# A change to a kernel

A Trainium2 kernel in Tile. Each change is traced through the code before it is run; then its result is given, and at the end why.

## The kernel

This version passes the check below. Parts that the changes do not touch are left out, as marked.

~~~python
from contextlib import ExitStack
import concourse.bass as bass
import concourse.tile as tile
from concourse import mybir
from concourse.masks import make_identity
from concourse._compat import with_exitstack
F32 = mybir.dt.float32
I32 = mybir.dt.int32
AF = mybir.ActivationFunctionType
ALU = mybir.AluOpType
AX = mybir.AxisListType
PSUM = bass.MemoryType.PSUM
P = 128
NEG = -1.0e30
EPS = 1e-5
@with_exitstack
def kernel_body(ctx: ExitStack, tc: tile.TileContext, a: dict, out: bass.AP):
    nc = tc.nc
    NB, S, D = a["x"].shape
    assert S == P
    T = NB * S
    KD = D // P
    H, HD = 16, 16
    HH = H // KD
    HQ = HH // 2
    VW = 2 * HD
    GB = 4
    NG = NB // GB
    GT = GB * S
    E0, F0 = a["L0_ffn_W2"].shape[0], a["L0_ffn_W2"].shape[1]
    E1, F1 = a["L1_ffn_W1"].shape[0], a["L1_ffn_W1"].shape[2]
# ... lines 32 to 38 stand in the diff
    LE = 2 * F0 * KD
    const = ctx.enter_context(tc.tile_pool(name="const", bufs=1))
    res = ctx.enter_context(tc.tile_pool(name="res", bufs=1))
    x0p = ExitStack()
    wp = ctx.enter_context(tc.tile_pool(name="wp", bufs=1))
    small = ctx.enter_context(tc.tile_pool(name="small", bufs=3))
# ... lines 45 to 53 left out
    x_sb = res.tile([P, NB, D], F32, name="x_sb")
    rsp, kvs = ExitStack(), ExitStack()
    rowp = rsp.enter_context(tc.tile_pool(name="rowp", bufs=2, side="right"))
    kvp = kvs.enter_context(tc.tile_pool(name="kvp", bufs=2, side="right"))
    xnp = x0p.enter_context(tc.tile_pool(name="xnp", bufs=1))
    w0p = x0p.enter_context(tc.tile_pool(name="w0p", bufs=1))
    at0 = ExitStack()
    ap0 = at0.enter_context(tc.tile_pool(name="at0", bufs=2))
    xnT = xnp.tile([P, KD, T], F32, name="xnT")
    def load_x(g):
        nc.sync.dma_start(
            x_sb[:, g * GB : (g + 1) * GB, :],
            a["x"][g * GB : (g + 1) * GB].rearrange("b p d -> p b d"),
        )
    def load_cols(name, shape, engine, pool=None):
        t = (pool or const).tile(shape, a[name].dtype, name=f"c_{name}", bufs=1)
        engine.dma_start(t, a[name])
        return t
    def load_row(name, n, engine, pool=None):
        t = (pool or const).tile([P, n], F32, name=f"r_{name}", bufs=1)
        engine.dma_start(t, a[name].rearrange("(o n) -> o n", o=1).broadcast_to([P, n]))
        return t
    def load_w(name, n, engine, pool=None):
# ... lines 77 to 123 stand in the diff
        half = heads[j * HQ * HD : (j + 1) * HQ * HD, :]
        nc.gpsimd.affine_select(
            out=half, in_=half, compare_op=ALU.is_ge, fill=0.0,
            base=0, pattern=[[-HD, HQ]], channel_multiplier=1,
        )
        nc.gpsimd.affine_select(
# ... lines 130 to 135 stand in the diff
        allow_small_or_imprecise_dtypes=True,
    )
    tri = const.tile([P, P], F32, name="tri")
    nc.gpsimd.memset(tri, 1.0)
    nc.gpsimd.affine_select(
        out=tri, in_=tri, compare_op=ALU.is_gt, fill=0.0,
        base=0, pattern=[[1, P]], channel_multiplier=-1,
    )
    ones = const.tile([P, P], F32, name="ones")
    nc.gpsimd.memset(ones, 1.0)
    tokid = const.tile([P, NB], I32, name="tokid")
    nc.gpsimd.iota(tokid, pattern=[[S, NB]], base=0, channel_multiplier=1)
    pidx0 = xnp.tile([P, NP0], F32, name="pidx0")
    nc.gpsimd.iota(
        pidx0, pattern=[[P, NP0]], base=0, channel_multiplier=0,
        allow_small_or_imprecise_dtypes=True,
    )
    low0 = xnp.tile([P, E0, E0], F32, name="low0")
    nc.gpsimd.memset(low0, 1.0)
    nc.gpsimd.affine_select(
        out=low0, in_=low0, compare_op=ALU.is_ge, fill=0.0,
        base=0, pattern=[[1, E0], [-1, E0]], channel_multiplier=0,
    )
    eidx = const.tile([P, E1], F32, name="eidx")
    nc.gpsimd.iota(
        eidx, pattern=[[1, E1]], base=0, channel_multiplier=0,
        allow_small_or_imprecise_dtypes=True,
    )
    ebase = const.tile([P, E1], F32, name="ebase")
    nc.gpsimd.iota(
        ebase, pattern=[[T, E1]], base=0, channel_multiplier=0,
        allow_small_or_imprecise_dtypes=True,
    )
    iidx = const.tile([P, NT1], F32, name="iidx")
    nc.gpsimd.iota(
        iidx, pattern=[[1, NT1]], base=0, channel_multiplier=0,
        allow_small_or_imprecise_dtypes=True,
    )
    low = const.tile([P, E1, E1], F32, name="low")
    nc.gpsimd.memset(low, 1.0)
    nc.gpsimd.affine_select(
# ... lines 177 to 202 stand in the diff
                xn = small.tile([P, D], F32, tag="xn", name=f"xn_{name}_{j}")
# ... lines 204 to 210 stand in the diff
                c = k * 2 + j
                nc.tensor.transpose(
                    pt[:, c * P : (c + 1) * P], xn[:, k * P : (k + 1) * P], ident
                )
        nc.scalar.copy(dst[:, :, off : off + 2 * P], pt.rearrange("p (k t) -> p k t", k=KD))
    def attention(layer, E, w, dispatch):
        rw = router_w[layer]
        groups = {}
        ap = None
        def load_kv(g):
            n = f"{layer}_{g}"
            cT = kvp.tile([P, KD, GT], F32, tag="cT", name=f"cT_{n}", bufs=1)
            nc.sync.dma_start(
                cT,
                a["ctxT"][:, g * GT : (g + 1) * GT].rearrange("(k p) t -> p k t", p=P),
            )
            if layer == 0:
                early(g)
            kT = kvp.tile([P, KD, GT], F32, tag="kT", name=f"kT_{n}")
            groups[g] = {"cT": cT, "kT": kT, "v": vz[g % 2]}
        def keys(g, m):
            cT, kT = groups[g]["cT"], groups[g]["kT"]
            ps = psum_o(f"psk_{layer}_{g}_{m}")
            for k in range(KD):
                nc.tensor.matmul(
                    ps, w["Wk"][:, k, m * P : (m + 1) * P], cT[:, k, :],
                    start=(k == 0), stop=(k == KD - 1),
                )
            nc.scalar.activation(kT[:, m, :], ps, AF.Identity, bias=w["bk"][:, m : m + 1])
        def vals(g, i):
            cT, v = groups[g]["cT"], groups[g]["v"]
            ps = psum_o(f"psv_{layer}_{g}_{i}")
            for j in range(2):
                for k in range(KD):
                    nc.tensor.matmul(
                        ps[:, j * D : (j + 1) * D],
                        cT[:, k, (i + j) * P : (i + j + 1) * P], w["Wv"][:, k, :],
                        start=(k == 0), stop=(k == KD - 1),
                    )
            nc.scalar.copy(
                v[:, i : i + 2].rearrange("p i (r x) (z d) -> p (i r) (x z) d", x=2, z=2)[
                    :, :, 0::3, :
                ],
# ... lines 254 to 259 stand in the diff
                    ps[:, :D], w["bv"][:, k : k + 1].broadcast_to([P, P]), w["Wo"][:, k, :],
                    start=(k == 0), stop=(k == KD - 1),
                )
            t = kvp.tile([P, D], F32, name=f"cy_{layer}", bufs=1)
            nc.vector.tensor_tensor(t, ps[:, :D], w["bo"], ALU.add)
            nc.vector.tensor_scalar(t, t, tgx[:, layer : layer + 1], None, ALU.mult)
            w["c"] = t
        def q_stats(g, i):
            if i == 0:
                groups[g]["nT"] = kvp.tile(
                    [P, KD, GT], F32, tag="nT", name=f"nT_{layer}_{g}", bufs=1
                )
            mv = small.tile([P, 2, 2], F32, tag="mvq", name=f"mvq_{layer}_{g}_{i}")
            groups[g]["mv", i] = mv
            for j in range(2):
                norm_stats(g * GB + i + j, mv, j)
        def q_turn(g, i):
            norm_turn(
                g * GB + i, groups[g]["mv", i], groups[g]["nT"], i * P, f"q{layer}_{g}_{i}"
            )
        def q_product(g, m):
            n = f"{layer}_{g}"
            if m == 0:
                groups[g]["qT"] = kvp.tile([P, KD, GT], F32, tag="qT", name=f"qT_{n}")
                if layer == 1:
                    mrow = kvp.tile([P, GT], F32, tag="mrow", name=f"mrow_{g}", bufs=1)
                    nc.sync.dma_start(
                        mrow,
                        mask_d[g * GB : (g + 1) * GB, :]
                        .rearrange("(o b) s -> o (b s)", o=1).broadcast_to([P, GT]),
                    )
                    groups[g]["mrow"] = mrow
            nT, qT = groups[g]["nT"], groups[g]["qT"]
            ps = psum_o(f"psq_{n}_{m}")
            for k in range(KD):
                nc.tensor.matmul(
                    ps, w["Wq"][:, k, m * P : (m + 1) * P], nT[:, k, :],
                    start=(k == 0), stop=(k == KD - 1),
                )
            bias = w["bq"][:, m : m + 1]
            if layer == 0:
                nc.vector.tensor_scalar(qT[:, m, :], ps, bias, QK_SCALE, ALU.add, ALU.mult)
            else:
# ... lines 303 to 325 stand in the diff
            b, m = units[u]
            cols = slice((b % GB) * P, (b % GB + 1) * P)
            kd = ap.tile([P, HQ, P], F32, tag="kd", name=f"kd_{layer}_{u}", bufs=3)
            nc.gpsimd.tensor_tensor(
                kd,
                groups[b // GB]["kT"][:, m, cols].unsqueeze(1).broadcast_to([P, HQ, P]),
                heads.unsqueeze(2).broadcast_to([P, HQ, P]),
                ALU.mult,
            )
            kds[u] = kd
        def scores(u):
            b, m = units[u]
            cols = slice((b % GB) * P, (b % GB + 1) * P)
            qT, kd = groups[b // GB]["qT"], kds.pop(u)
            ps = psum_a(f"pss_{layer}_{u}")
            if layer == 0:
                for j in range(2):
                    nc.tensor.matmul(
                        ps[:, j, :], ident_b, causal_b.unsqueeze(1).broadcast_to([P, HQ, P]),
# ... lines 345 to 353 left out
            mx = small.tile([P, HH], F32, tag="mx", name=f"mx_{layer}_{u}")
# ... lines 355 to 448 left out
        def route_product(b):
# ... lines 450 to 462 left out
            else:
                nc.vector.tensor_tensor(
                    lg, src, router_b.unsqueeze(1).broadcast_to([P, 2, E]), ALU.add
                )
        def route_send(g):
            rows, lg = routes.pop(g)
            return dispatch(g, lg, rows)
        def route(g, pool):
# ... lines 471 to 475 left out
        def run(pool, along, leave=False):
            nonlocal ap
            ap = pool
            NU = len(units)
            first, then, last = {}, {}, {}
            senders = {}
            def piece(g):
                if g not in senders:
                    senders[g] = route_send(g)
# ... lines 485 to 503 stand in the diff
                put(then, u + 3, turn_inverse, b)
                put(last, u + 3, scale, b)
                put(then, u + 4, output, b)
                g = b // GB
# ... lines 508 to 525 stand in the diff
                for fn, args in then.pop(u, []):
                    fn(*args)
                if u < NU:
                    exps(u)
                if 0 <= u - 3 < NU:
                    values(u - 3)
# ... lines 532 to 538 stand in the diff
            return small.tile(shp, F32, tag=f"{tag}{len(shp)}", name=f"{tag}_{name}", bufs=2)
        rk = rank[:, E0 - E :].unsqueeze(1).broadcast_to(shape)
        cur, found = sc, []
        for i in range(2):
# ... lines 543 to 545 left out
            nc.vector.tensor_tensor(hot, cur, m.unsqueeze(2).broadcast_to(shape), ALU.is_equal)
            nc.vector.tensor_tensor(hot, hot, rk, ALU.mult)
            first = tmp("first", [P, nb])
            nc.vector.tensor_reduce(first, hot, AX.X, ALU.max)
            nc.vector.tensor_tensor(hot, hot, first.unsqueeze(2).broadcast_to(shape), ALU.is_equal)
            found.append((hot, m))
            if i == 0:
                cur = tmp("rest")
                nc.vector.scalar_tensor_tensor(cur, hot, NEG, sc, ALU.mult, ALU.add)
        return found
    zero = xnp.tile([P, RW], F32, name="zero")
    nc.gpsimd.memset(zero, 0.0)
    nc.gpsimd.iota(
        zero[:, D : D + 1].bitcast(I32), pattern=[[0, 1]], base=T, channel_multiplier=1
    )
    xs = tc.dram_tile([E1 * T + P, RW], F32, name="xs")
# ... lines 562 to 569 stand in the diff
                zero[:, :D].unsqueeze(1).broadcast_to([P, NP0, D]),
            )
        elif g == 1:
            for e in range(0, E0, 4):
# ... lines 574 to 586 left out
        n = E1 * T // P // 8
        xz = xs.rearrange("(n p) w -> p n w", p=P)
        if g >= 2:
            for i in range((g - 2) * 4, (g - 1) * 4):
                m = n + (i == 7)
                nc.sync.dma_start(
                    xz[:, i * n : i * n + m, :], zero.unsqueeze(1).broadcast_to([P, m, RW])
                )
    st0 = {}
    for name in ("cnt0", "room0", "off0"):
        st0[name] = xnp.tile([P, E0], F32, name=name)
        nc.vector.memset(st0[name], 0.0)
    base0 = xnp.tile([P, 1], F32, name="base0")
    nc.vector.memset(base0, 0.0)
    seen0 = xnp.tile([P, NP0], F32, name="seen0")
# ... lines 602 to 604 left out
    def send0(g, sc, rows):
        shape = [P, GB, E0]
        row = lambda t: t.unsqueeze(1).broadcast_to(shape)
        def tmp(tag, shp, dt=F32):
            return xnp.tile(shp, dt, tag="z" + tag, name=f"z{tag}_{g}")
# ... lines 610 to 619 left out
        cnt, room, off = st0["cnt0"], st0["room0"], st0["off0"]
        for i in range(GB):
            nc.vector.tensor_tensor(at[:, i, :], ps[:, i * E0 : (i + 1) * E0], cnt, ALU.add)
            nc.vector.tensor_tensor(cnt, cnt, ps[:, n + i * E0 : n + (i + 1) * E0], ALU.add)
        yield
        ri = tmp("ri", [P, E0], I32)
        nc.vector.tensor_scalar(ri, cnt, float(P - 1), None, ALU.add)
        nc.vector.tensor_scalar(ri, ri, -P, None, ALU.bitwise_and)
        need = tmp("need", [P, E0])
        nc.vector.tensor_copy(need, ri)
        more = tmp("more", [P, E0])
        nc.vector.tensor_tensor(more, need, room, ALU.subtract)
        lo = tmp("lo", [P, E0, E0])
        nc.vector.tensor_tensor(lo, low0, more.unsqueeze(1).broadcast_to([P, E0, E0]), ALU.mult)
        end = tmp("end", [P, E0])
        nc.vector.tensor_reduce(end, lo, AX.X, ALU.add)
        nc.vector.tensor_scalar(end, end, base0, None, ALU.add)
        jump = tmp("jump", [P, E0])
        nc.vector.tensor_tensor(jump, end, need, ALU.subtract)
        nc.vector.tensor_tensor(jump, jump, off, ALU.subtract)
        past = tmp("past", shape)
        nc.vector.tensor_tensor(past, at, row(room), ALU.is_ge)
        nc.vector.tensor_tensor(past, past, row(jump), ALU.mult)
        nc.vector.tensor_tensor(at, at, row(off), ALU.add)
        nc.vector.tensor_tensor(at, at, past, ALU.add)
        to = tmp("to", [P, 2, GB])
        for c, h in enumerate((h1, h2)):
            nc.vector.tensor_tensor(past, at, h, ALU.mult)
# ... lines 648 to 655 stand in the diff
                    out_offset=bass.IndirectOffsetOnAxis(ap=to0[:, g, c, i : i + 1], axis=0),
                    in_=rows[i // 2][:, i % 2, :D], in_offset=None,
                )
                tc.declare_no_dep(ins.ins, group="sent0", reason="rows are distinct")
                tc.add_to_no_dep_group("sent0", ins.ins)
        yield
        nc.vector.tensor_copy(base0, end[:, E0 - 1 : E0])
        nc.vector.tensor_tensor(more, need, room, ALU.is_gt)
        nc.vector.tensor_tensor(more, more, jump, ALU.mult)
        nc.vector.tensor_tensor(off, off, more, ALU.add)
        nc.vector.tensor_copy(room, need)
        big = tmp("big", [P, NP0, E0])
        shape_b = [P, NP0, E0]
        nc.vector.tensor_tensor(
            big, pidx0.unsqueeze(2).broadcast_to(shape_b),
            end.unsqueeze(1).broadcast_to(shape_b), ALU.is_ge,
        )
        part = tmp("part", [P, NP0])
        nc.vector.tensor_reduce(part, big, AX.X, ALU.add)
        nc.vector.tensor_tensor(seen0, seen0, part, ALU.add)
        yield
        ex = tmp("ex", shape)
        nc.vector.tensor_tensor(ex, sc, s1.unsqueeze(2).broadcast_to(shape), ALU.subtract)
        nc.scalar.activation(ex, ex, AF.Exp)
        sm = tmp("sm", [P, GB])
        nc.vector.tensor_reduce(sm, ex, AX.X, ALU.add)
        nc.vector.reciprocal(sm, sm)
        nc.vector.tensor_scalar(gate0[:, g, 0, :], sm, tgf[:, 0:1], None, ALU.mult)
# ... lines 684 to 693 stand in the diff
    nc.vector.tensor_copy(ecol0, seen0)
    nc.vector.tensor_scalar(ecol0, ecol0, E0 - 1, 8, ALU.bitwise_and, ALU.logical_shift_left)
    assert E0 == 16 and D == 256
    BECAUSE = "made on the chip from counts, and held to the table's ends there"
    got0 = {}
    def gather0(t):
# ... lines 700 to 706 stand in the diff
            )
            got0[t, c] = y
    def add0(t):
        g, i = t // GB, t % GB
        for c in range(2):
            nc.vector.scalar_tensor_tensor(
                x_sb[:, t, :], got0.pop((t, c)), gate0[:, g, c, i : i + 1], x_sb[:, t, :],
                ALU.mult, ALU.add,
            )
    with tc.tile_pool(name="f0", bufs=2, reuse_waits="tile") as fp:
        def shared_up(tb):
            hT = fp.tile([P, 2, GT], F32, tag="xT0", name=f"hs_{tb}")
            for c in range(2):
                ps = psum_a(f"pu0_{tb}_{c}")
                for j in range(2):
                    col = (j * 2 + c) * P
                    for k in range(KD):
                        nc.tensor.matmul(
                            ps[:, j, :], ws1[:, k, col : col + P],
                            xnT[:, k, tb * GT : (tb + 1) * GT],
                            start=(k == 0), stop=(k == KD - 1),
                        )
                sg = fp.tile([P, GT], F32, tag="sg", name=f"sgs_{tb}_{c}", bufs=3)
                nc.scalar.activation(sg, ps[:, 1, :], AF.Silu)
                nc.vector.tensor_tensor(hT[:, c, :], ps[:, 0, :], sg, ALU.mult)
# ... lines 732 to 747 left out
        def fetch0(u):
            xg = fp.tile([P, UN, D], F32, tag="xg0", name=f"xg0_{u}", bufs=3)
# ... lines 750 to 788 left out
        def turn_h0(u, h):
            pt = psum_t(f"ht0_{u}")
            for j in range(UN):
                nc.tensor.transpose(pt[:, j * P : (j + 1) * P], h[:, j, :], ident)
            hT = fp.tile([P, UN, P], F32, tag="hT0", name=f"hT0_{u}")
            nc.scalar.copy(hT.rearrange("p j t -> p (j t)"), pt)
            return hT
        def down0(u, hT):
            y = fp.tile([P, UN, D], F32, tag="y0", name=f"y0_{u}")
            for i in range(0, UN, 2):
# ... lines 799 to 810 left out
            nc.sync.dma_start(
                yb0[u * UN * P : (u + 1) * UN * P, :].rearrange("(j p) d -> p j d", p=P), y
            )
        wait = None
        for tb in range(NG):
            s = shared_up(tb)
            if wait is not None:
                shared_down(*wait)
            wait = s
        shared_down(*wait)
# ... lines 821 to 829 stand in the diff
            if u + 2 < NU:
                got.append(fetch0(u + 2))
            h = up0(u, xT) if u < NU else None
            if u + 1 < NU:
                xT = turn_x0(u + 1, got.pop(0))
# ... lines 835 to 857 stand in the diff
    w1_sb = w1p.tile([P, E1 * WE], F32, name="w1_sb")
    xacc = tc.dram_tile([T + P, D], F32, name="xacc")
    tabp = ctx.enter_context(tc.tile_pool(name="tabp", bufs=1))
# ... lines 861 to 863 left out
    cnt = res.tile([P, NB + 1, E1], F32, name="cnt")
    nc.vector.memset(cnt[:, 0, :], 0.0)
    def send(g, sc, rows):
        shape = [P, GB, E1]
        row = lambda t: t.unsqueeze(1).broadcast_to(shape)
        def tmp(tag, shp, dt=F32):
            return small.tile(shp, dt, tag=tag, name=f"{tag}_{g}", bufs=2)
# ... lines 871 to 873 left out
        yield
# ... lines 875 to 879 left out
        for i in range(GB):
            b = g * GB + i
            nc.vector.tensor_tensor(
                cnt[:, b + 1, :], cnt[:, b, :], ps[:, n + i * E1 : n + (i + 1) * E1], ALU.add
            )
        at = tmp("at", shape)
        nc.vector.tensor_tensor(
            at, ps[:, :n].rearrange("p (b e) -> p b e", e=E1),
            cnt[:, g * GB : (g + 1) * GB, :], ALU.add,
        )
        yield
# ... lines 891 to 896 left out
        nc.vector.tensor_scalar(g1, g1, tgf[:, 1:2], None, ALU.mult)
        for j, r in enumerate(rows):
            half = slice(2 * j, 2 * j + 2)
            nc.vector.tensor_tensor(r[:, :, D + 2], ex[:, half], g1[:, half], ALU.mult)
# ... lines 901 to 906 left out
        to = tmp("to", [P, 2, GB])
        for c, h in enumerate((h1, h2)):
            nc.vector.tensor_tensor(pick, at, h, ALU.mult)
            nc.vector.tensor_reduce(to[:, c, :], pick, AX.X, ALU.add)
        toi = tmp("toi", [P, 2, GB], I32)
        nc.vector.tensor_copy(toi, to)
        nc.vector.tensor_tensor(pick, h1, row(eidx), ALU.mult)
        for j, r in enumerate(rows):
# ... lines 915 to 926 stand in the diff
                    in_=rows[i // 2][:, i % 2, :], in_offset=None,
# ... lines 928 to 933 stand in the diff
        nc.vector.tensor_tensor(lo, low, n.unsqueeze(1).broadcast_to([P, E1, E1]), ALU.mult)
        end = tabp.tile([P, E1], F32, name=f"end_{name}")
        nc.vector.tensor_reduce(end, lo, AX.X, ALU.add)
        return end
    def table(n, skip, count, name):
        shape = [P, count, E1]
        bi = lambda t: t.unsqueeze(2).broadcast_to(shape)
        be = lambda t: t.unsqueeze(1).broadcast_to(shape)
        idx = iidx[:, :count]
        end = cumulate(n, name)
        ra = tabp.tile([P, E1], F32, name=f"ra_{name}")
        nc.vector.tensor_tensor(ra, n, end, ALU.subtract)
        if skip is not None:
            nc.vector.tensor_tensor(ra, ra, skip, ALU.add)
        nc.vector.scalar_tensor_tensor(ra, ra, float(P), ebase, ALU.mult, ALU.add)
        big = tabp.tile([P, NT1 - NA, E1], F32, tag="big", name=f"big_{name}")[:, :count]
        nc.vector.tensor_tensor(big, bi(idx), be(end), ALU.is_ge)
        et = tabp.tile([P, count], F32, name=f"et_{name}")
        nc.vector.tensor_reduce(et, big, AX.X, ALU.add)
        hot = tabp.tile([P, count, E1], F32, name=f"hot_{name}")
        nc.vector.tensor_tensor(hot, bi(et), be(eidx), ALU.is_equal)
        row = tabp.tile([P, count], F32, name=f"row_{name}")
        nc.vector.tensor_tensor(big, hot, be(ra), ALU.mult)
        nc.vector.tensor_reduce(row, big, AX.X, ALU.add)
        nc.vector.scalar_tensor_tensor(row, idx, float(P), row, ALU.mult, ALU.add)
        none = tabp.tile([P, count], F32, name=f"none_{name}")
        nc.vector.tensor_scalar(none, et, float(E1), float(2 * E1 * T), ALU.is_ge, ALU.mult)
        nc.vector.tensor_tensor(row, row, none, ALU.add)
        nc.vector.tensor_scalar(row, row, float(E1 * T), None, ALU.min)
        row_i = tabp.tile([P, count], I32, name=f"rowi_{name}")
        nc.vector.tensor_copy(row_i, row)
# ... lines 965 to 976 stand in the diff
        nc.vector.tensor_scalar(fi, n, float(add), None, ALU.add)
        nc.vector.tensor_scalar(fi, fi, 7, None, ALU.arith_shift_right)
        nc.vector.tensor_copy(f, fi)
# ... lines 980 to 995 stand in the diff
        w2_sb.append(t.rearrange("p e d -> p (e d)"))
    for e in range(E1):
        nc.sync.dma_start(
# ... lines 999 to 1002 left out
    nc.sync.dma_start(
        b2_sb, a["L1_ffn_b2"].rearrange("(o e) d -> o (e d)", o=1).broadcast_to([P, E1 * D])
    )
    w2_sb = []
    for c in range(W2_EARLY):
        load_w2(c, w1p)
    dispatch1.append(send)
# ... lines 1010 to 1024 stand in the diff
    w2s = ExitStack()
    w2p = w2s.enter_context(tc.tile_pool(name="w2p", bufs=1, side="right", reuse_waits="tile"))
    def entry(i, k, eng, top):
        t, j = (tables[0][0], i) if i < NA else (tables[1], i - NA)
        return nc.values_load(
            t[k][0:1, j : j + 1], engines=[eng], min_val=0, max_val=top,
            skip_runtime_bounds_check_because=BECAUSE,
        )
    def of_tile(i, k):
        t, j = (tables[0][0], i) if i < NA else (tables[1], i - NA)
        return t[k][..., j : j + 1]
    def fetch(i):
        at = entry(i, 2, mybir.EngineType.SP, E1 * T)
        xg = fp.tile([P, RW], F32, tag="xg", name=f"xg_{i}", bufs=6)
        ins = nc.sync.dma_start(xg, xs[bass.ds(at, P), :])
        if i < NA:
            tc.add_to_no_dep_group("sent", ins.ins)
        return xg
    def gates(i, xg):
        gate = fp.tile([P, 2], F32, tag="gate", name=f"gate_{i}", bufs=4)
        nc.gpsimd.tensor_scalar(
            gate[:, 1:2], xg[:, D + 1 : D + 2], of_tile(i, 0), None, ALU.is_equal
        )
        nc.gpsimd.tensor_scalar(
            gate[:, 0:1], gate[:, 1:2], xg[:, D + 3 : D + 4], xg[:, D + 2 : D + 3],
            ALU.mult, ALU.add,
        )
        return gate
    def turn_x(i, xg):
        pt = psum_t(f"xt_{i}")
        for k in range(KD):
            nc.tensor.transpose(pt[:, k * P : (k + 1) * P], xg[:, k * P : (k + 1) * P], ident)
# ... lines 1057 to 1073 left out
    def turn_h(i, h):
        hT = fp.tile([P, FC1, P], F32, tag="hT", name=f"hT_{i}")
        for j in range(0, FC1, 4):
            pt = psum_t(f"ht_{i}_{j}")
            for c in range(4):
                nc.tensor.transpose(
                    pt[:, c * P : (c + 1) * P], h[:, (j + c) * P : (j + c + 1) * P], ident
# ... lines 1081 to 1089 left out
    def down1(i, hT, xg, gate):
# ... lines 1091 to 1093 left out
        for c in range(FC1):
            nc.tensor.matmul(
                po[:, :D], hT[:, c, :], w2_sb[c][:, bass.ds(e256, D)],
                start=(c == 0), stop=(c == FC1 - 1),
# ... lines 1098 to 1104 left out
        nc.gpsimd.indirect_dma_start(
            out=xacc,
            out_offset=bass.IndirectOffsetOnAxis(ap=xg[:, D : D + 1].bitcast(I32), axis=0),
# ... lines 1108 to 1113 stand in the diff
    xT = turn_x(0, xgs[0])
    hT = None
    for i in range(NT1 + 1):
        if i + 3 < NT1:
            xgs[i + 3] = fetch(i + 3)
# ... lines 1119 to 1125 stand in the diff
            xT = turn_x(i + 1, xgs[i + 1])
        if i > 0:
            down1(i - 1, hT, xgs.pop(i - 1), gs.pop(i - 1))
        hT = turn_h(i, h) if i < NT1 else None
    nc.sync.dma_start(out.rearrange("b p d -> (b p) d"), xacc[:T, :])
    w2s.close()
    rsp.close()
def _laid_out(i):
# ... lines 1134 to 1137 left out
    a["ctxT"] = n["ctx_1024"].reshape(-1, d).T
    a["mask"] = n["mask_BxS_ik0"].T
    for layer in range(2):
        for s in ("q", "k"):
            a[f"L{layer}_xattn_b{s}"] = n[f"L{layer}_xattn_b{s}"].reshape(-1, P).T
    for s in ("q", "k", "v", "o"):
        a[f"L1_xattn_W{s}"] = n[f"L1_xattn_W{s}"].T
    a["L0_ffn_Wg"] = n["L0_ffn_Wg"].T
    a["L1_ffn_b1"] = n["L1_ffn_b1"].reshape(-1, P).T
    return {k: np.ascontiguousarray(v) for k, v in a.items()}
def kernel(**inputs):
# ... lines 1149 to 1151 left out
    from concourse import mybir as _mybir
    from concourse.bass_utils import run_bass_kernel_spmd as _run
    nc = _bacc.Bacc("TRN2", target_bir_lowering=False, num_devices=1)
    shape = tuple(inputs["x"].shape)
    arrays, args = {}, {}
    for name, v in _laid_out(inputs).items():
        arrays[f"in_{name}_dram"] = v
        args[name] = nc.dram_tensor(
# ... lines 1160 to 1168 left out
~~~

## The check

Each version is built for the chip and then run in the instruction-level simulator with its race detector on. The run must end, and the outputs must be finite and agree with the reference within bounds. A version can fail by a data race, a semaphore race, a deadlock, NaN or inf, wrong values, a read of memory that it has not written, or a refusal by the build. The simulator fills memory that was never written with NaN and refuses most reads of bytes that still belong to an earlier tile. Tile gives a tile its slot at its first write; tiles of one tag take their slots in the order in which the code first writes them, while other ready work may be reordered; a deadlock over slots is found when the kernel is built.

## Change 1, to the kernel above

~~~diff
--- before.py
+++ after.py
@@ -32,7 +32,7 @@
     FC1 = F1 // P
     QK_SCALE = 0.25
     NT1 = 2 * T // P + E1 - 1
-    NA = (2 * (T - GT) - E1 * (P - 1) + P - 1) // P
+    NA = (2 * (T - 2 * GT) - E1 * (P - 1) + P - 1) // P
     RW = D + 4
     UN = 4
     NP0 = -(-(2 * T // P + E0 - 1) // UN) * UN
@@ -77,47 +77,32 @@
         t = (pool or wp).tile([P, KD, n], F32, name=f"w_{name}", bufs=1)
         engine.dma_start(t, a[name].rearrange("(k p) n -> p k n", p=P))
         return t
-    load_x(0)
     def load_attn(layer, eng, pool):
         pre = f"L{layer}_xattn_"
         w = {}
-        for s in ("k", "q", "v", "o"):
+        for s in ("k", "q"):
             w["W" + s] = load_w(pre + "W" + s, D, eng, pool)
-            if s in ("k", "q"):
-                w["b" + s] = load_cols(pre + "b" + s, [P, KD], eng, pool)
+        for s in ("k", "q"):
+            w["b" + s] = load_cols(pre + "b" + s, [P, KD], eng, pool)
+        for s in ("v", "o"):
+            w["W" + s] = load_w(pre + "W" + s, D, eng, pool)
         w["bv"] = pool.tile([P, KD], F32, name=f"c_{pre}bv", bufs=1)
         with nc.allow_non_contiguous_dma(reason="a column of 256"):
             eng.dma_start(w["bv"], a[pre + "bv"].rearrange("(k p) -> p k", p=P))
         w["bo"] = load_row(pre + "bo", D, eng, pool)
         return w
-    attn_w = [load_attn(0, nc.scalar, ap0), load_attn(1, nc.gpsimd, kvp)]
+    attn_w = [load_attn(0, nc.scalar, ap0), {}]
     gx = load_row("g_xattn", 2, nc.scalar)
     gf = load_row("g_ffn", 2, nc.scalar)
-    mask_i = load_cols("mask", [P, NB], nc.gpsimd)
-    router_w = [
-        load_w("L0_ffn_Wg", E0, nc.gpsimd),
-        load_w("L1_ffn_router_w", E1, nc.gpsimd),
-    ]
-    router_b = load_row("L1_ffn_router_b", E1, nc.gpsimd)
     xs0 = tc.dram_tile([NP0 * P, D], F32, name="xs0")
     yb0 = tc.dram_tile([NP0 * P, D], F32, name="yb0")
-    b1_sb = load_cols("L1_ffn_b1", [P, E1 * FC1], nc.gpsimd)
-    ws1 = load_w("L0_ffn_Ws1", 2 * D, nc.gpsimd, xnp)
-    ws2 = load_w("L0_ffn_Ws2", D, nc.gpsimd, xnp)
+    vz = [kvp.tile([P, GB, H, VW], F32, name=f"vz{i}", bufs=1) for i in range(2)]
+    for t in vz:
+        nc.vector.memset(t, 0.0)
     ident = const.tile([P, P], F32, name="ident")
     make_identity(nc, ident)
     expo = const.tile([P, 2], F32, name="expo")
     nc.gpsimd.memset(expo, -0.5)
-    causal = const.tile([P, P], F32, name="causal")
-    nc.gpsimd.memset(causal, 0.0)
-    nc.gpsimd.affine_select(
-        out=causal, in_=causal, compare_op=ALU.is_ge, fill=NEG,
-        base=0, pattern=[[-1, P]], channel_multiplier=1,
-    )
-    causal_b = const.tile([P, P], mybir.dt.bfloat16, name="causal_b")
-    nc.vector.tensor_copy(causal_b, causal)
-    ident_b = const.tile([P, P], mybir.dt.bfloat16, name="ident_b")
-    nc.vector.tensor_copy(ident_b, ident)
     heads = const.tile([P, HQ], F32, name="heads")
     nc.gpsimd.memset(heads, 1.0)
     for j in range(2):
@@ -130,6 +115,16 @@
             out=half, in_=half, compare_op=ALU.is_ge, fill=0.0,
             base=HD - 1, pattern=[[HD, HQ]], channel_multiplier=-1,
         )
+    causal = const.tile([P, P], F32, name="causal")
+    nc.gpsimd.memset(causal, 0.0)
+    nc.gpsimd.affine_select(
+        out=causal, in_=causal, compare_op=ALU.is_ge, fill=NEG,
+        base=0, pattern=[[-1, P]], channel_multiplier=1,
+    )
+    causal_b = const.tile([P, P], mybir.dt.bfloat16, name="causal_b")
+    nc.vector.tensor_copy(causal_b, causal)
+    ident_b = const.tile([P, P], mybir.dt.bfloat16, name="ident_b")
+    nc.vector.tensor_copy(ident_b, ident)
     rank = const.tile([P, E0], F32, name="rank")
     nc.gpsimd.iota(
         rank, pattern=[[-1, E0]], base=E0, channel_multiplier=0,
@@ -177,26 +172,31 @@
         out=low, in_=low, compare_op=ALU.is_ge, fill=0.0,
         base=0, pattern=[[1, E1], [-1, E1]], channel_multiplier=0,
     )
+    router_w = [
+        load_w("L0_ffn_Wg", E0, nc.gpsimd),
+        load_w("L1_ffn_router_w", E1, nc.gpsimd),
+    ]
+    router_b = load_row("L1_ffn_router_b", E1, nc.gpsimd)
+    b1_sb = load_cols("L1_ffn_b1", [P, E1 * FC1], nc.gpsimd)
+    ws1 = load_w("L0_ffn_Ws1", 2 * D, nc.gpsimd, xnp)
+    ws2 = load_w("L0_ffn_Ws2", D, nc.gpsimd, xnp)
     tgx = const.tile([P, 2], F32, name="tgx")
-    nc.scalar.activation(tgx, gx, AF.Tanh)
     tgf = const.tile([P, 2], F32, name="tgf")
-    nc.scalar.activation(tgf, gf, AF.Tanh)
-    qscale = const.tile([P, NB], F32, name="qscale")
-    nc.vector.tensor_scalar(qscale, mask_i, 0.0, QK_SCALE, ALU.not_equal, ALU.mult)
     mask_d = tc.dram_tile([NB, S], F32, name="mask_d")
-    with nc.allow_non_contiguous_dma(reason="2048 scales, once"):
-        nc.sync.dma_start(mask_d.rearrange("b s -> s b"), qscale)
-    vz = [kvp.tile([P, GB, H, VW], F32, name=f"vz{i}", bufs=1) for i in range(2)]
-    for t in vz:
-        nc.gpsimd.memset(t, 0.0)
+    def load_mask():
+        mask_i = load_cols("mask", [P, NB], nc.sync)
+        qscale = const.tile([P, NB], F32, name="qscale")
+        nc.vector.tensor_scalar(qscale, mask_i, 0.0, QK_SCALE, ALU.not_equal, ALU.mult)
+        with nc.allow_non_contiguous_dma(reason="2048 scales, once"):
+            nc.sync.dma_start(mask_d.rearrange("b s -> s b"), qscale)
     def norm_stats(b, mv, i):
         st = small.tile([P, 6], F32, tag="st", name=f"st_{b}")
         nc.vector.bn_stats(st, x_sb[:, b, :])
         nc.vector.bn_aggr(mv[:, i, :], st)
+        if i == 1:
+            nc.gpsimd.tensor_scalar(mv[:, :, 1], mv[:, :, 1], EPS, None, ALU.add)
+            nc.gpsimd.tensor_tensor(mv[:, :, 1], mv[:, :, 1], expo, ALU.pow)
     def norm_turn(b, mv, dst, off, name, rows=None):
-        rstd = small.tile([P, 2], F32, tag="rstd", name=f"rstd_{name}")
-        nc.gpsimd.tensor_scalar(rstd, mv[:, :, 1], EPS, None, ALU.add)
-        nc.gpsimd.tensor_tensor(rstd, rstd, expo, ALU.pow)
         pt = psum_t(f"nt_{name}")
         for j in range(2):
             if rows is None:
@@ -204,7 +204,7 @@
             else:
                 xn = rows[:, j, :D]
             nc.vector.tensor_scalar(
-                xn, x_sb[:, b + j, :], mv[:, j, 0:1], rstd[:, j : j + 1],
+                xn, x_sb[:, b + j, :], mv[:, j, 0:1], mv[:, j, 1:2],
                 ALU.subtract, ALU.mult,
             )
             for k in range(KD):
@@ -254,6 +254,9 @@
                 ps.rearrange("p (r x d) -> p r x d", x=2, d=HD),
             )
         def constant():
+            if layer == 0:
+                nc.scalar.activation(tgx, gx, AF.Tanh)
+                nc.scalar.activation(tgf, gf, AF.Tanh)
             ps = psum_o(f"bo_{layer}")
             for k in range(KD):
                 nc.tensor.matmul(
@@ -303,23 +306,11 @@
                 nc.vector.scalar_tensor_tensor(
                     qT[:, m, :], ps, bias, groups[g]["mrow"], ALU.add, ALU.mult
                 )
-            if m == KD - 1:
-                xg = x_sb[:, g * GB : (g + 1) * GB, :]
-                nc.gpsimd.tensor_tensor(
-                    xg, xg, w["c"].unsqueeze(1).broadcast_to([P, GB, D]), ALU.add
-                )
-        def prepare_kv(g):
-            load_kv(g)
-            for m in range(KD):
-                keys(g, m)
-            for i in range(0, GB, 2):
-                vals(g, i)
-        def prepare_q(g):
-            for i in range(0, GB, 2):
-                q_stats(g, i)
-                q_turn(g, i)
-            for m in range(KD):
-                q_product(g, m)
+        def add_constant(g):
+            xg = x_sb[:, g * GB : (g + 1) * GB, :]
+            nc.gpsimd.tensor_tensor(
+                xg, xg, w["c"].unsqueeze(1).broadcast_to([P, GB, D]), ALU.add
+            )
         kds, sc, mxs, pr, pTs, sums, av, rss, rTs, oTs = ({} for _ in range(10))
         units = [(b, m) for b in range(NB) for m in range(KD)]
         def spread(u):
@@ -485,19 +476,24 @@
                 next(senders[g], None)
             def put(where, u, fn, *args):
                 where.setdefault(u, []).append((fn, args))
+            if layer == 0:
+                for i in range(0, GB, 2):
+                    put(then, i // 2, vals, 0, i)
+                put(then, 2, constant)
+            put(last, 3, add_constant, 0)
             for g in range(1, NG):
                 u = (g - 1) * GB * KD
-                if g not in groups:
-                    put(first, u, load_kv, g)
-                    for m in range(KD):
-                        put(then, u + 1 + m, keys, g, m)
-                    for i in range(0, GB, 2):
-                        put(then, u + 3 + i // 2, vals, g, i)
+                put(first, u, load_kv, g)
+                for m in range(KD):
+                    put(then, u + 1 + m, keys, g, m)
+                for i in range(0, GB, 2):
+                    put(then, u + 3 + i // 2, vals, g, i)
                 for i in range(0, GB, 2):
                     put(last, u + i // 2, q_stats, g, i)
                     put(then, u + 2 + i // 2, q_turn, g, i)
                 for m in range(KD):
                     put(then, u + 5 + m, q_product, g, m)
+                put(last, u + 7, add_constant, g)
             for b in range(NB):
                 u = b * KD + KD - 1
                 put(last, u + 2, inverse, b)
@@ -508,18 +504,22 @@
                 if b % 2 and not (leave and g == NG - 1):
                     put(then, u + 5, route_turn, b - 1, ap)
                     put(then, u + 6, route_product, b - 1)
-                    if b % GB == GB - 1:
-                        for i in range(8):
+                    if b % GB == GB - 1 and g < NG - 2:
+                        for i in range(12):
                             put(last, u + 7 + i, piece, g)
+                    elif b % GB == GB - 1:
+                        for i in range(12):
+                            put(last, u + 6 + i, piece, g)
                 put(first, b * KD, along, b)
-            spread(0)
+            for u in range(2):
+                spread(u)
             u = 0
             while u < NU or first or then or last:
                 for fn, args in first.pop(u, []):
                     fn(*args)
                 if u < NU:
-                    if u + 1 < NU:
-                        spread(u + 1)
+                    if u + 2 < NU:
+                        spread(u + 2)
                     scores(u)
                 if 0 <= u - 2 < NU:
                     turn(u - 2)
@@ -532,7 +532,7 @@
                 for fn, args in last.pop(u, []):
                     fn(*args)
                 u += 1
-        return prepare_kv, prepare_q, run, route, constant
+        return load_kv, keys, vals, constant, q_stats, q_turn, q_product, run, route
     def top2(sc, E, name, nb=NB):
         shape = [P, nb, E]
         def tmp(tag, shp=shape):
@@ -562,8 +562,14 @@
     w1_0 = w0p.tile([P, E0 * LE], F32, name="w1_0")
     w2_0 = w0p.tile([P, E0 * D], F32, name="w2_0")
     def early(g):
+        if g == 0:
+            load_x(0)
         if g + 1 < NG:
             load_x(g + 1)
+        if g == 1:
+            load_mask()
+        if g == 2:
+            attn_w[1].update(load_attn(1, nc.sync, kvp))
         if g == 0:
             nc.sync.dma_start(
                 xs0.rearrange("(p r) w -> p r w", p=P),
@@ -648,8 +654,7 @@
             nc.vector.tensor_reduce(to[:, c, :], past, AX.X, ALU.add)
         nc.vector.tensor_copy(to0[:, g], to)
         for i in range(GB):
-            if i % 2 == 0:
-                yield
+            yield
             for c in range(2):
                 ins = nc.gpsimd.indirect_dma_start(
                     out=xs0,
@@ -684,10 +689,16 @@
         nc.vector.tensor_tensor(ex, ex, h2, ALU.mult)
         nc.vector.tensor_reduce(sm, ex, AX.X, ALU.add)
         nc.vector.tensor_tensor(gate0[:, g, 1, :], sm, gate0[:, g, 0, :], ALU.mult)
-    kv, q, run, _, constant = attention(0, E0, attn_w[0], send0)
-    kv(0)
-    constant()
-    q(0)
+    load_kv, keys, _, _, q_stats, q_turn, q_product, run, _ = attention(0, E0, attn_w[0], send0)
+    load_kv(0)
+    for m in range(KD):
+        keys(0, m)
+    for i in range(0, GB, 2):
+        q_stats(0, i)
+    for i in range(0, GB, 2):
+        q_turn(0, i)
+    for m in range(KD):
+        q_product(0, m)
     run(ap0, lambda b: None)
     at0.close()
     ecol0 = xnp.tile([P, NP0], I32, name="ecol0")
@@ -700,7 +711,11 @@
         g, i = t // GB, t % GB
         rows = min(2 * GT * (g + 1) + (E0 - 1) * P, NP0 * P)
         for c in range(2):
-            y = kvp.tile([P, D], F32, tag="yg", name=f"yg_{t}_{c}", bufs=4)
+            if g < NG - 1:
+                n = (t * 2 + c) % (KD * T // D)
+                y = xnT.rearrange("p k (n d) -> p (k n) d", d=D)[:, n, :]
+            else:
+                y = kvp.tile([P, D], F32, tag="yg", name=f"yg_{t}_{c}", bufs=4)
             nc.gpsimd.indirect_dma_start(
                 out=y, out_offset=None, in_=yb0[:rows, :],
                 in_offset=bass.IndirectOffsetOnAxis(ap=to0[:, g, c, i : i + 1], axis=0),
@@ -821,9 +836,26 @@
         NU = NP0 // UN
         dispatch1 = []
         got = [fetch0(0), fetch0(1)]
-        kv, q, run, route1, constant = attention(1, E1, attn_w[1], lambda *z: dispatch1[0](*z))
-        kv(0)
+        load_kv, keys, vals, constant, q_stats, q_turn, q_product, run, route1 = attention(
+            1, E1, attn_w[1], lambda *z: dispatch1[0](*z)
+        )
+        load_kv(0)
+        for m in range(KD):
+            keys(0, m)
+        for i in range(0, GB, 2):
+            vals(0, i)
         constant()
+        extra = {}
+        for g in range(NG - 1):
+            last = -(-(2 * GT * (g + 1) + (E0 - 1) * P) // (UN * P))
+            for i in range(GB):
+                extra.setdefault(last, []).append((gather0, g * GB + i))
+                extra.setdefault(min(last + 2 + i // 2, NU), []).append((add0, g * GB + i))
+            if g == 0:
+                for i in range(2):
+                    extra.setdefault(last + 3 + i, []).append((q_stats, 0, 2 * i))
+                    extra.setdefault(last + 4 + i, []).append((q_turn, 0, 2 * i))
+                    extra.setdefault(last + 5 + i, []).append((q_product, 0, i))
         xT = turn_x0(0, got.pop(0))
         hTs = None
         for u in range(NU + 1):
@@ -835,23 +867,9 @@
             if hTs is not None:
                 down0(u - 1, hTs)
             hTs = turn_h0(u, h) if u < NU else None
-            for g in range(NG):
-                last = -(-(2 * GT * (g + 1) + (E0 - 1) * P) // (UN * P))
-                t = g * GB
-                if u == last + 1:
-                    add0(t)
-                    add0(t + 1)
-                    gather0(t + 2)
-                    gather0(t + 3)
-                if u == last + 2:
-                    add0(t + 2)
-                    add0(t + 3)
-                    if g == 0:
-                        q(0)
-                if u == last:
-                    gather0(t)
-                    gather0(t + 1)
-        kv(1)
+            for fn, *args in extra.pop(u, []):
+                fn(*args)
+        assert not extra
     x0p.close()
     w1p = ctx.enter_context(tc.tile_pool(name="w1p", bufs=1, reuse_waits="tile"))
     WE = KD * F1
@@ -915,12 +933,8 @@
             nc.vector.tensor_reduce(
                 r[:, :, D + 1], pick[:, 2 * j : 2 * j + 2, :], AX.X, ALU.add
             )
-        if g == NG - 2:
+        for i in range(GB):
             yield
-            tables.append(full_tiles(cnt[:, (NG - 1) * GB, :]))
-        for i in range(GB):
-            if i % 2 == 0:
-                yield
             for c in range(2):
                 ins = nc.gpsimd.indirect_dma_start(
                     out=xs, out_offset=bass.IndirectOffsetOnAxis(ap=toi[:, c, i : i + 1], axis=0),
@@ -928,6 +942,9 @@
                 )
                 tc.declare_no_dep(ins.ins, group="sent", reason="rows are distinct")
                 tc.add_to_no_dep_group("sent", ins.ins)
+        if g == NG - 3:
+            yield
+            yield from full_tiles(cnt[:, (NG - 2) * GB, :])
     tables = []
     def cumulate(n, name):
         lo = tabp.tile([P, E1, E1], F32, tag="lo", name=f"lo_{name}")
@@ -965,12 +982,12 @@
         col_i = tabp.tile([P, count], I32, name=f"coli_{name}")
         nc.vector.tensor_scalar(col_i, et, float(E1 - 1), float(WE), ALU.min, ALU.mult)
         bT = tabp.tile([P, FC1, count], F32, name=f"bT_{name}")
-        b1v = b1_sb.rearrange("p (e c) -> p c e", c=FC1)
-        for c in range(FC1):
-            big = tabp.tile([P, NT1 - NA, E1], F32, tag="bb", name=f"bb_{name}_{c}")[:, :count]
+        def biases(c):
+            big = tabp.tile([P, NT1 - NA, E1], F32, tag="big", name=f"bb_{name}_{c}")[:, :count]
+            b1v = b1_sb.rearrange("p (e c) -> p c e", c=FC1)
             nc.vector.tensor_tensor(big, hot, be(b1v[:, c, :]), ALU.mult)
             nc.vector.tensor_reduce(bT[:, c, :], big, AX.X, ALU.add)
-        return et, col_i, row_i, bT, end
+        return (et, col_i, row_i, bT, end), biases
     def tiles_of(n, add, name):
         f = tabp.tile([P, E1], F32, name=f"tf_{name}")
         fi = tabp.tile([P, E1], I32, name=f"ti_{name}")
@@ -980,16 +997,23 @@
         return f
     def full_tiles(n):
         full = tiles_of(n, 0, "a")
-        t = table(full, None, NA, "a")
+        t, biases = table(full, None, NA, "a")
         used = tabp.tile([P, E1], F32, name="used")
         nc.vector.tensor_tensor(used, full, t[-1], ALU.subtract)
         nc.vector.tensor_scalar(used, used, float(NA), 0.0, ALU.add, ALU.max)
         nc.vector.tensor_tensor(used, used, full, ALU.min)
-        return t, used
+        tables.append((t, used))
+        for c in range(FC1):
+            if c % 2 == 0:
+                yield
+            biases(c)
     def rest_tiles(used):
         n = tiles_of(cnt[:, NB, :], P - 1, "b")
         nc.vector.tensor_tensor(n, n, used, ALU.subtract)
-        return table(n, used, NT1 - NA, "b")
+        t, biases = table(n, used, NT1 - NA, "b")
+        for c in range(FC1):
+            biases(c)
+        tables.append(t)
     def load_w2(c, pool):
         t = pool.tile([P, E1, D], F32, name=f"w2_sb{c}")
         nc.sync.dma_start(t, a["L1_ffn_W2"][:, c * P : (c + 1) * P, :].rearrange("e p d -> p e d"))
@@ -1010,15 +1034,17 @@
     def start_sum(b):
         nc.sync.dma_start(xacc[b * P : (b + 1) * P, :], x_sb[:, b, :])
     def beside(b):
-        if b < GB:
-            add0(NB - GB + b)
-        if b < GB // 2:
-            gather0(NB - GB // 2 + b)
+        n = NB - GB
+        if b == 0:
+            gather0(n)
+            gather0(n + 1)
+        if 1 <= b <= GB:
+            add0(n + b - 1)
+            if b + 1 < GB:
+                gather0(n + b + 1)
         if b >= 3:
             start_sum(b - 3)
     run(ap1, beside, leave=True)
-    for b in range(NB - 3, NB):
-        start_sum(b)
     at1.close()
     kvs.close()
     fp = ctx.enter_context(tc.tile_pool(name="f1", bufs=2, reuse_waits="tile"))
@@ -1108,6 +1134,8 @@
             in_=y, in_offset=None, compute_op=ALU.add,
         )
     xgs = {i: fetch(i) for i in range(3)}
+    for b in range(NB - 3, NB):
+        start_sum(b)
     for c in range(W2_EARLY, FC1):
         load_w2(c, w2p)
     gs = {0: gates(0, xgs[0])}
@@ -1119,7 +1147,7 @@
         if i + 4 == NA:
             with tc.high_priority():
                 route1(NG - 1, fp)
-                tables.append(rest_tiles(tables[0][1]))
+                rest_tiles(tables[0][1])
         h = up1(i, xT) if i < NT1 else None
         if i + 1 < NT1:
             gs[i + 1] = gates(i + 1, xgs[i + 1])
~~~

### Trace

1. The hunks, in order.
 - NA now subtracts 2*GT.
 - Weight loads are reordered. Layer 1's weights and the mask move into `early`. `vz` is cleared on the Vector engine.
 - `norm_stats` finishes rstd in place in `mv[:, :, 1]` when `i == 1`, and `norm_turn` reads it there.
 - The layer 0 Tanh calls move into `constant`. `add_constant` is split from `q_product`.
 - `run` gets vals(0), 12 pieces per group, and a spread two units ahead (tag `kd`, bufs=3).
 - `send0` and `send` yield per block.
 - The layer 0 start is written out. `gather0` lands in `xnT` slots for g < NG-1.
 - A dictionary `extra` schedules gathers, adds and layer 1's q work. `kv(1)` is gone.
 - Full tables are made by group NG-3 with staged `biases`, and tag `bb` becomes `big`.
 - `beside` is changed, the last three `start_sum` calls are moved, and `rest_tiles` appends its table itself.

2. Sizes. The text "2048 scales" gives T = 2048, NB = 16, KD = 2, NG = 4, GT = 512; the assert gives E0 = 16, D = 256. NP0 = 48 and NU = 12. E1's value is in an input that is not printed; 8 is used only as an example: NT1 = 39 and NA goes from 17 to (2048 - 1016 + 127)//128 = 9. Can two groups always give 9 full tiles? The sum of floors is at least (2048 - 1016)/128 = 8.06, so 9. The loop reaches `i + 4 == NA` at i = 5, just after fetch(8), and fetch(9) follows `rest_tiles`. This closes.

3. Does a fetch with i < NA escape the sends of groups 0 to 2? It only joins the group, while the sends also declare against it; on that reading the fetch keeps its own dependencies on earlier sends. Its rows are whole tiles from groups 0 and 1, and later sends go past those counts.

4. Layer 0 `run`: `put(first, 0, load_kv, 1)` writes cT_0_1 (bufs=1) before `vals(0, 0)` and `vals(0, 2)` at units 0 and 1 read cT_0_0. Is it a slot cycle? The new load waits for the old tile's matmuls. Those of `vals` need only cT_0_0, Wv and a PSUM tile. In the code's order the `psum_o` tiles are vals(0,0), vals(0,2), then keys(1,0), so none of the awaited matmuls sits behind a user of cT_0_1. No cycle is visible.

5. `kd`: at unit u the tiles u, u+1 and u+2 live before `kds.pop(u)`, which is 3 of 3 slots. Spread(8) at u = 6 needs group 1 keys from unit 1, and spread(9) at u = 7 those from unit 2. This fits.

6. `add_constant(0)` at last 3 follows `constant` at then 2, and the queries of group 0 have already read x. For g = 1, q_turn runs at 2 and 3 and the addition at 7. The normalised x is still the one without the constant.

7. Pieces. Group 0 starts at 7+7 = 14 and runs to 25, group 1 at 22 to 33. In `send0` the printed yields give 8 segments, plus any in the left-out lines. State room/off/base0 is updated before the last printed segments, and at unit 22 group 0's piece comes first in the list. For layer 1, group 1 uses 7 printed segments, one for the table and FC1/2 for biases; with FC1 = 8 that is 12 pieces, exactly covered. FC1 itself is not printed.

8. Gathers. `last` is ceil((1024(g+1)+1920)/512) = 6, 8, 10. Group 0 uses `xnT` slots 0 to 7 at u = 6 and is added at 8 and 9. Group 1 uses 8 to 15 at u = 8. Group 2 has n = 16..23 mod 16 = 0..7 at u = 10, after the adds at 9. At u = 6, down0(5) has written rows to 3072, above the 2944 gathered. All keys are at most 12, so the loop empties them.

9. Layer 1's q work in `extra`, with last = 6. The trip i = 0 appends `q_stats(0, 0)` under 9, `q_turn(0, 0)` under `last + 4 + i` = 10, and `q_product(0, 0)` under `last + 5 + i` = 11. The trip i = 1 appends `q_stats(0, 2)` under 10, `q_turn(0, 2)` under 11 and `q_product(0, 1)` under 12. Does list 11 have the turn before the product? `append` keeps insertion order, so `q_product(0, 0)` stands ahead of `q_turn(0, 2)`. The loop `for fn, *args in extra.pop(u, [])` runs them in that order.

10. What does the product read? `nT[:, k, :]`, all GT = 512 columns, for k = 0 and 1. What has been written? `norm_turn` writes `dst[:, :, off : off + 2 * P]`. `q_turn(0, 0)` has off = 0, so columns 0 to 255. Columns 256 to 511 come only from `q_turn(0, 2)` with off = 256, which is traced afterwards. Tile takes dependencies from the traced order, so the copy becomes a later write that waits for the read; it can never supply it.

11. Could an older value fill the gap? The tile is new, nT_1_0, made in `q_stats(0, 0)` under tag `nT` with bufs=1. Its slot belonged to layer 0's nT tiles, so the upper columns still hold another tile's bytes. The removed `q(0)` used `prepare_q`, which did both turns before either product. In layer 0 the new start also completes both turns first, and `run` has turns at u+2 and u+3 against products at u+5 and u+6. Only `extra` has the crossing, and it does not depend on T or E0, since both keys are offsets of the same `last`.

12. Remaining places. `beside` gathers 12 and 13 at b = 0, adds each block once for b = 1..4, and `start_sum(b - 3)` follows the additions. The shared tag `big` has its previous reader finished before each `biases` trip. `attn_w[1].update` fills the same dictionary that layer 1 receives.

13. Weighing: the one fault found is on every schedule. The first matmul of layer 1's group 0 query product takes 256 columns of nT_1_0 that nobody has written under that name. The simulator is expected to refuse that read before any output can be compared.

Verdict before the run: it reads memory that it has not written, or goes out of bounds (chance of passing: 3 in 100).

### Result

The version read memory that it had not written, or went out of bounds.

~~~text
RuntimeError: Attempt to read data for sbuf tensor nT_1_0_3740 (id: 549) accessed memory that's potentially conflicting with
  - nT_0_3_1319 (line 272, id: 251)
~~~

## Trying a fix

Steps 9 to 11 found it. The message's nT_1_0 is the tile `q_product(0, 0)` reads under key 11, ahead of `q_turn(0, 2)`; nT_0_3 is the layer 0 tile whose bytes still fill columns 256 to 511. Both products must follow both turns.

~~~diff
--- before.py
+++ after.py
@@ -856,5 +856,5 @@
                     extra.setdefault(last + 3 + i, []).append((q_stats, 0, 2 * i))
                     extra.setdefault(last + 4 + i, []).append((q_turn, 0, 2 * i))
-                    extra.setdefault(last + 5 + i, []).append((q_product, 0, i))
+                    extra.setdefault(last + 6, []).append((q_product, 0, i))
         xT = turn_x0(0, got.pop(0))
         hTs = None
~~~

Both products now stand under key 12, after the turns under 10 and 11, so all 512 columns of nT_1_0 are written first. Key 12 is the last trip of the loop, so `assert not extra` still holds, and product 0 precedes product 1. What remains is a second fault that the refusal hid: the twelve pieces cover the biases exactly only if FC1 is 8, and the nine early tiles were never reached. Chance of passing: 82 in 100.

The patched version passed the check.

The run confirms that no read of unwritten columns remains, and no second fault showed in the simulator; the patched version was not run on a chip. The patch cures the fault. It gives up only the separate trip of `q_product(0, 0)`, now at key 12 beside the other product. The forecast's "nine early tiles" rests on step 2's example E1, which is not printed, and its "twelve pieces" covering the biases rests partly on left-out lines.

## Why change 1 failed

The deciding rule is stated with the check: the simulator refuses most reads of bytes that still belong to an earlier tile. Tile takes its dependencies from the traced order, so a write traced after a read cannot supply it. Before the change, `prepare_q` protected these lines by tracing both turns before either product.

A chip would be harmed too (not run). By the code, the m = 0 queries of blocks 2 and 3, half of the group's m = 0 queries, would come from layer 0's stale normalised rows.

The trace in hindsight. Steps 9 to 11 decided it, and they hold. The message confirms the tile that was read and the old owner, including its layer; the order in list 11 follows from the code, and the pass of the patched version, which differs only in the key of `q_product(0, 0)`, bears it out. Step 3 rests on a guess about how the `sent` group treats a fetch; step 7 rests on left-out lines and an unprinted FC1, and step 2 on an example E1. The failing run settles none of these. The patched version keeps those lines, so in the simulator they did not fail; that says nothing about a chip.

To carry over. When straight-line calls are turned into a schedule keyed by loop trip, expand the keys and check, for each consumer that reads a whole tile, that every producer of a part of it is traced before it, for instance under an earlier key or earlier in the same list.
